# A change to a kernel

A Trainium2 kernel in Tile. Each change is traced through the code before it is run; then its result is given, and at the end why.

## The reference

~~~python
import numpy as np
import jax
import jax.numpy as jnp
def _softmax(x, axis=-1):
    return jax.nn.softmax(x, axis=axis)
def _gelu(x):
    return jax.nn.gelu(x, approximate=True)
def _silu(x):
    return jax.nn.silu(x)
def _sigmoid(x):
    return jax.nn.sigmoid(x)
def _layernorm(x, axis=-1, eps=1e-5):
    m = jnp.mean(x, axis=axis, keepdims=True)
    v = jnp.var(x, axis=axis, keepdims=True)
    return (x - m) / jnp.sqrt(v + eps)
def _scatter_add(tgt, idx, src, axis=0):
    return tgt.at[idx].add(src)
def _segment_sum(src, seg, n):
    return jax.ops.segment_sum(src, seg, n)
kernel_name = 'mk_conv_seq_d1_conv_nchw128_649724'
def setup_inputs(seed: int = 0):
    np.random.seed(seed)
    _w = jnp.asarray
    def _rec_inputs():
        import jax
        import jax.numpy as jnp
        _gk = jax.random.key(seed)
        x = -0.0003482 + 1 * jax.random.normal(jax.random.fold_in(_gk, 1), (16, 128, 96, 96), jnp.float32)
        return x
    x = _rec_inputs()
    def _L0_conv_setup():
        import jax, jax.numpy as jnp
        import numpy as np
        from jax import lax
        B, C, H, W = (16, 128, 96, 96)
        HEADS = 8
        HEAD_DIM = C // HEADS
        HID = 4 * C
        EPS = 1e-05
        def _layernorm(x, w, b):
            mu = jnp.mean(x, axis=-1, keepdims=True)
            var = jnp.mean(jnp.square(x - mu), axis=-1, keepdims=True)
            return (x - mu) / jnp.sqrt(var + EPS) * w + b
        def _l2norm(x):
            n = jnp.sqrt(jnp.sum(jnp.square(x), axis=-1, keepdims=True))
            return x / jnp.maximum(n, 1e-12)
        def _attention(xn, wq, wk, wv, wp):
            b, h, w, c = xn.shape
            q = xn @ wq.T
            k = xn @ wk.T
            v = xn @ wv.T
            def split(t):
                return t.reshape(b, h * w, HEADS, HEAD_DIM).transpose(0, 2, 3, 1)
            q, k, v = (split(q), split(k), split(v))
            q = _l2norm(q)
            k = _l2norm(k)
            scale = HEAD_DIM ** (-0.5)
            attn = jnp.einsum('bhcn,bhdn->bhcd', q, k) * scale
            attn = jax.nn.softmax(attn, axis=-1)
            out = jnp.einsum('bhcd,bhdn->bhcn', attn, v)
            out = out.transpose(0, 3, 1, 2).reshape(b, h, w, c)
            return out @ wp.T
        def _ffn(xn_nchw, w_in, w_dw, w_out):
            h1 = jnp.einsum('bchw,oc->bohw', xn_nchw, w_in[:, :, 0, 0])
            h2 = lax.conv_general_dilated(h1, w_dw, window_strides=(1, 1), padding=((1, 1), (1, 1)), dimension_numbers=('NCHW', 'OIHW', 'NCHW'), feature_group_count=HID)
            h3 = jax.nn.gelu(h2, approximate=False)
            return jnp.einsum('bchw,oc->bohw', h3, w_out[:, :, 0, 0])
        key = jax.random.key(seed)
        ks = jax.random.split(key, 12)
        def lin(k, o, i):
            return (jax.random.normal(k, (o, i), jnp.float32) / np.sqrt(i)).astype(jnp.float32)
        return {'x': jax.random.normal(ks[0], (B, C, H, W), jnp.float32), 'ln1_w': jnp.ones((C,), jnp.float32), 'ln1_b': jnp.zeros((C,), jnp.float32), 'wq': lin(ks[1], C, C), 'wk': lin(ks[2], C, C), 'wv': lin(ks[3], C, C), 'wp': lin(ks[4], C, C), 'ln2_w': jnp.ones((C,), jnp.float32), 'ln2_b': jnp.zeros((C,), jnp.float32), 'w_in': (jax.random.normal(ks[5], (HID, C, 1, 1), jnp.float32) / np.sqrt(C)).astype(jnp.float32), 'w_dw': (jax.random.normal(ks[6], (HID, 1, 3, 3), jnp.float32) / 3.0).astype(jnp.float32), 'w_out': (jax.random.normal(ks[7], (C, HID, 1, 1), jnp.float32) / np.sqrt(HID)).astype(jnp.float32)}
    _L0_conv_all = _L0_conv_setup()
    _L0_conv_in = {k: v for k, v in _L0_conv_all.items() if k in ('ln1_w', 'ln1_b', 'wq', 'wk', 'wv', 'wp', 'ln2_w', 'ln2_b', 'w_in', 'w_dw', 'w_out', )}
    del _L0_conv_all
    return {
        "x": x,
        "L0_conv_ln1_w": _L0_conv_in["ln1_w"],
        "L0_conv_ln1_b": _L0_conv_in["ln1_b"],
        "L0_conv_wq": _L0_conv_in["wq"],
        "L0_conv_wk": _L0_conv_in["wk"],
        "L0_conv_wv": _L0_conv_in["wv"],
        "L0_conv_wp": _L0_conv_in["wp"],
        "L0_conv_ln2_w": _L0_conv_in["ln2_w"],
        "L0_conv_ln2_b": _L0_conv_in["ln2_b"],
        "L0_conv_w_in": _L0_conv_in["w_in"],
        "L0_conv_w_dw": _L0_conv_in["w_dw"],
        "L0_conv_w_out": _L0_conv_in["w_out"],
    }
def reference(x, L0_conv_ln1_w, L0_conv_ln1_b, L0_conv_wq, L0_conv_wk, L0_conv_wv, L0_conv_wp, L0_conv_ln2_w, L0_conv_ln2_b, L0_conv_w_in, L0_conv_w_dw, L0_conv_w_out):
    import jax
    import jax.numpy as jnp
    def _L0_conv_ref(x, ln1_w, ln1_b, wq, wk, wv, wp, ln2_w, ln2_b, w_in, w_dw, w_out):
        import jax, jax.numpy as jnp
        import numpy as np
        from jax import lax
        B, C, H, W = (16, 128, 96, 96)
        HEADS = 8
        HEAD_DIM = C // HEADS
        HID = 4 * C
        EPS = 1e-05
        def _layernorm(x, w, b):
            mu = jnp.mean(x, axis=-1, keepdims=True)
            var = jnp.mean(jnp.square(x - mu), axis=-1, keepdims=True)
            return (x - mu) / jnp.sqrt(var + EPS) * w + b
        def _l2norm(x):
            n = jnp.sqrt(jnp.sum(jnp.square(x), axis=-1, keepdims=True))
            return x / jnp.maximum(n, 1e-12)
        def _attention(xn, wq, wk, wv, wp):
            b, h, w, c = xn.shape
            q = xn @ wq.T
            k = xn @ wk.T
            v = xn @ wv.T
            def split(t):
                return t.reshape(b, h * w, HEADS, HEAD_DIM).transpose(0, 2, 3, 1)
            q, k, v = (split(q), split(k), split(v))
            q = _l2norm(q)
            k = _l2norm(k)
            scale = HEAD_DIM ** (-0.5)
            attn = jnp.einsum('bhcn,bhdn->bhcd', q, k) * scale
            attn = jax.nn.softmax(attn, axis=-1)
            out = jnp.einsum('bhcd,bhdn->bhcn', attn, v)
            out = out.transpose(0, 3, 1, 2).reshape(b, h, w, c)
            return out @ wp.T
        def _ffn(xn_nchw, w_in, w_dw, w_out):
            h1 = jnp.einsum('bchw,oc->bohw', xn_nchw, w_in[:, :, 0, 0])
            h2 = lax.conv_general_dilated(h1, w_dw, window_strides=(1, 1), padding=((1, 1), (1, 1)), dimension_numbers=('NCHW', 'OIHW', 'NCHW'), feature_group_count=HID)
            h3 = jax.nn.gelu(h2, approximate=False)
            return jnp.einsum('bchw,oc->bohw', h3, w_out[:, :, 0, 0])
        x_hwc = x.transpose(0, 2, 3, 1)
        xn1 = _layernorm(x_hwc, ln1_w, ln1_b)
        attn_out = _attention(xn1, wq, wk, wv, wp)
        x = x + attn_out.transpose(0, 3, 1, 2)
        x_hwc = x.transpose(0, 2, 3, 1)
        xn2 = _layernorm(x_hwc, ln2_w, ln2_b).transpose(0, 3, 1, 2)
        x = x + _ffn(xn2, w_in, w_dw, w_out)
        return x
    def _gn(v, G=32, eps=1e-5):
        B_, C_, H_, W_ = v.shape
        g = v.reshape(B_, G, C_ // G, H_, W_)
        m = jnp.mean(g, axis=(2, 3, 4), keepdims=True)
        s = jnp.var(g, axis=(2, 3, 4), keepdims=True)
        return ((g - m) / jnp.sqrt(s + eps)).reshape(v.shape)
    def _ln_c(v, eps=1e-6):
        m = jnp.mean(v, axis=1, keepdims=True)
        s = jnp.var(v, axis=1, keepdims=True)
        return (v - m) / jnp.sqrt(s + eps)
    def _ln_t(v, eps=1e-5):
        m = jnp.mean(v, axis=-1, keepdims=True)
        s = jnp.var(v, axis=-1, keepdims=True)
        return (v - m) / jnp.sqrt(s + eps)
    def _to_tokens(v):
        B_, C_, H_, W_ = v.shape
        return v.reshape(B_, C_, H_ * W_).transpose(0, 2, 1)
    def _from_tokens(t, like):
        B_, C_, H_, W_ = like.shape
        return t.transpose(0, 2, 1).reshape(B_, C_, H_, W_)
    x = _L0_conv_ref(x, L0_conv_ln1_w, L0_conv_ln1_b, L0_conv_wq, L0_conv_wk, L0_conv_wv, L0_conv_wp, L0_conv_ln2_w, L0_conv_ln2_b, L0_conv_w_in, L0_conv_w_dw, L0_conv_w_out)
    return x
~~~

## The kernel

This version passes the check below.

~~~python
from contextlib import ExitStack
import concourse.bass as bass
import concourse.tile as tile
from concourse import mybir
from concourse.masks import make_block_diagonal, make_identity
from concourse._compat import with_exitstack
F32 = mybir.dt.float32
AF = mybir.ActivationFunctionType
ALU = mybir.AluOpType
AX = mybir.AxisListType
PSUM = bass.MemoryType.PSUM
HEADS = 8
EPS = 1e-5
UR = 4
BR = 12
PE_CHUNK = 3
@with_exitstack
def tile_restormer_block(
    ctx: ExitStack,
    tc: tile.TileContext,
    x: bass.AP,
    ln1_w: bass.AP,
    ln1_b: bass.AP,
    wq: bass.AP,
    wk: bass.AP,
    wv: bass.AP,
    wp: bass.AP,
    ln2_w: bass.AP,
    ln2_b: bass.AP,
    w_in: bass.AP,
    w_dw: bass.AP,
    w_out: bass.AP,
    out: bass.AP,
):
    nc = tc.nc
    B, C, H, W = x.shape
    P = 128
    HID = w_in.shape[0]
    NCH = HID // P
    NB, NU, UPB = H // BR, H // UR, BR // UR
    UT = UR * W
    TPU = UT // P
    NTOK = H * W
    HP, WP = H + 2, W + 2
    D = C // HEADS
    assert C == P and UT % P == 0 and H % BR == 0 and NCH == 4
    xv = x.rearrange("b c h w -> b c (h w)")
    ov = out.rearrange("b c h w -> b c (h w)")
    const = ctx.enter_context(tc.tile_pool(name="const", bufs=1))
    xpool = ctx.enter_context(tc.tile_pool(name="xpool", bufs=2 * NB))
    p_tr = ctx.enter_context(tc.tile_pool(name="p_tr", bufs=2, space=PSUM))
    p_h = ctx.enter_context(tc.tile_pool(name="p_h", bufs=3, space=PSUM))
    p_o = ctx.enter_context(tc.tile_pool(name="p_o", bufs=2, space=PSUM))
    p_g = ctx.enter_context(tc.tile_pool(name="p_g", bufs=1, space=PSUM))
    xbs = {}
    def load(i):
        for b in range(NB):
            load_band(i, b)
    def load_band(i, b):
        t = xpool.tile([P, BR * W], F32, tag="xb", name=f"xb_{i}_{b}")
        nc.sync.dma_start(out=t, in_=xv[i, :, b * BR * W : (b + 1) * BR * W])
        xbs[i, b] = t
    ident = const.tile([P, P], F32, name="ident")
    make_identity(nc, ident)
    blocks = const.tile([P, P], F32, name="blocks")
    make_block_diagonal(nc, blocks, D)
    ones = const.tile([P, 1], F32, name="ones")
    nc.gpsimd.memset(ones, 1.0)
    mhalf = const.tile([P, 4], F32, name="mhalf")
    nc.gpsimd.memset(mhalf, -0.5)
    def column(v, name):
        t = const.tile([P, 1], F32, name=name)
        nc.scalar.dma_start(out=t, in_=v.rearrange("(c o) -> c o", o=1))
        return t
    w1, b1 = column(ln1_w, "w1"), column(ln1_b, "b1")
    w2, b2 = column(ln2_w, "w2"), column(ln2_b, "b2")
    wv_sb = const.tile([P, P], F32, name="wv_sb")
    nc.scalar.dma_start(out=wv_sb, in_=wv)
    dw = const.tile([P, NCH, 9], F32, name="dw")
    nc.scalar.dma_start(out=dw, in_=w_dw.rearrange("(n p) o kh kw -> p n (o kh kw)", p=P))
    wqkT = const.tile([P, 2 * P], F32, name="wqkT")
    cqk = const.tile([1, 2 * P], F32, name="cqk")
    wpT = const.tile([P, P], F32, name="wpT")
    winT = const.tile([P, NCH - 1, P], F32, name="winT")
    woutT = const.tile([P, NCH, P], F32, name="woutT")
    comp = const.tile([P, 9, P], F32, name="comp")
    for b in range(NB):
        load_band(0, b)
    with tc.tile_pool(name="setup", bufs=1) as sp, tc.tile_pool(name="setup2", bufs=2) as sp2:
        wqk_sb = sp.tile([P, 2, P], F32, name="wqk_sb")
        nc.scalar.dma_start(out=wqk_sb[:, 0, :], in_=wq)
        nc.scalar.dma_start(out=wqk_sb[:, 1, :], in_=wk)
        wp_sb = sp.tile([P, P], F32, name="wp_sb")
        nc.scalar.dma_start(out=wp_sb, in_=wp)
        win_sb = sp.tile([P, NCH, P], F32, name="win_sb")
        nc.scalar.dma_start(out=win_sb, in_=w_in.rearrange("(n p) c kh kw -> p n (c kh kw)", p=P))
        wout_sb = sp.tile([P, HID], F32, name="wout_sb")
        nc.scalar.dma_start(out=wout_sb, in_=w_out.rearrange("c j kh kw -> c (j kh kw)"))
        def transposed(dst, src):
            pt = p_tr.tile([P, P], F32, tag="tr", name="pt")
            nc.tensor.transpose(pt, src, ident)
            nc.vector.tensor_copy(dst, pt)
        wqkT0 = sp.tile([P, 2 * P], F32, name="wqkT0")
        for z in range(2):
            transposed(wqkT0[:, z * P : (z + 1) * P], wqk_sb[:, z, :])
        nc.vector.tensor_scalar(wqkT, wqkT0, w1, None, ALU.mult)
        pc = p_tr.tile([1, 2 * P], F32, tag="tr", name="pc")
        nc.tensor.matmul(pc, lhsT=b1, rhs=wqkT0, start=True, stop=True)
        nc.vector.tensor_copy(cqk, pc)
        transposed(wpT, wp_sb)
        for n in range(NCH):
            if n != PE_CHUNK:
                transposed(winT[:, n, :], win_sb[:, n, :])
            transposed(woutT[:, n, :], wout_sb[:, n * P : (n + 1) * P])
        for t in range(9):
            wt = sp2.tile([P, P], F32, tag="wt", name="wt")
            nc.vector.tensor_scalar(
                wt, win_sb[:, PE_CHUNK, :], dw[:, PE_CHUNK, t : t + 1], None, ALU.mult
            )
            transposed(comp[:, t, :], wt)
    pad = ctx.enter_context(tc.tile_pool(name="pad", bufs=1))
    xns = [pad.tile([P, HP, WP], F32, tag=f"xn{k}", name=f"xn{k}") for k in range(min(B, 2))]
    for xn in xns:
        nc.gpsimd.memset(xn[:, 0, :], 0.0)
        nc.gpsimd.memset(xn[:, HP - 1, :], 0.0)
        nc.gpsimd.memset(xn[:, 1 : HP - 1, 0:1], 0.0)
        nc.gpsimd.memset(xn[:, 1 : HP - 1, WP - 1 : WP], 0.0)
    small = ctx.enter_context(tc.tile_pool(name="small", bufs=4))
    xhp = ctx.enter_context(tc.tile_pool(name="xhp", bufs=3))
    att = ctx.enter_context(tc.tile_pool(name="att", bufs=1))
    keep = ctx.enter_context(tc.tile_pool(name="keep", bufs=2))
    h1p = ctx.enter_context(tc.tile_pool(name="h1p", bufs=2))
    h3p = ctx.enter_context(tc.tile_pool(name="h3p", bufs=5))
    def interior(i, u):
        return xns[i % 2][:, 1 + u * UR : 1 + (u + 1) * UR, 1 : 1 + W]
    def rows(t):
        return t.rearrange("p (r w) -> p r w", w=W)
    def x_unit(i, u):
        b, s = divmod(u, UPB)
        return xbs[i, b][:, s * UT : (s + 1) * UT]
    def normalised(xt, name):
        pT = p_tr.tile([P, TPU, P], F32, tag="tr", name=f"pT_{name}")
        for j in range(TPU):
            nc.tensor.transpose(pT[:, j, :], xt[:, j * P : (j + 1) * P], ident)
        st = small.tile([P, TPU, 6], F32, tag="st", name=f"st_{name}")
        mv = small.tile([P, TPU, 2], F32, tag="mv", name=f"mv_{name}")
        for j in range(TPU):
            nc.vector.bn_stats(st[:, j, :], pT[:, j, :])
            nc.vector.bn_aggr(mv[:, j, :], st[:, j, :])
        ve = small.tile([P, TPU], F32, tag="ve", name=f"ve_{name}")
        nc.vector.tensor_scalar(ve, mv[:, :, 1], EPS, None, ALU.add)
        rstd = small.tile([P, TPU], F32, tag="rstd", name=f"rstd_{name}")
        nc.gpsimd.tensor_tensor(rstd, ve, mhalf[:, :TPU], ALU.pow)
        nb = small.tile([P, TPU], F32, tag="nb", name=f"nb_{name}")
        nc.vector.scalar_tensor_tensor(nb, mv[:, :, 0], -1.0, rstd, ALU.mult, ALU.mult)
        zT = xhp.tile([P, TPU, P], F32, tag="zT", name=f"zT_{name}")
        for j in range(TPU):
            nc.scalar.activation(
                zT[:, j, :], pT[:, j, :], AF.Identity,
                bias=nb[:, j : j + 1], scale=rstd[:, j : j + 1],
            )
        pB = p_tr.tile([P, UT], F32, tag="tr", name=f"pB_{name}")
        for j in range(TPU):
            nc.tensor.transpose(pB[:, j * P : (j + 1) * P], zT[:, j, :], ident)
        return zT, pB
    grams, sums, mats = {}, {}, {}
    def ln1_unit(i, u):
        if u == 0:
            grams[i] = p_g.tile([P, P], F32, tag="g", name=f"g_{i}")
            sums[i] = keep.tile([P, NU], F32, tag="sums", name=f"sums_{i}")
        zT, pB = normalised(x_unit(i, u), f"a{i}_{u}")
        for j in range(TPU):
            nc.tensor.matmul(
                grams[i], lhsT=zT[:, j, :], rhs=zT[:, j, :],
                start=(u == 0 and j == 0), stop=(u == NU - 1 and j == TPU - 1),
            )
        nc.scalar.activation(
            interior(i, u), rows(pB), AF.Identity, accum_out=sums[i][:, u : u + 1]
        )
    def attention(i):
        def sb(shape, tag, pool=att):
            return pool.tile(shape, F32, tag=tag, name=f"{tag}_{i}")
        def ps(shape, tag):
            return p_tr.tile(shape, F32, tag="tr", name=f"{tag}_{i}")
        s = sb([P, 1], "s")
        nc.vector.tensor_reduce(s, sums[i], AX.X, ALU.add)
        g = sb([P, P], "gsb")
        nc.vector.tensor_copy(g, grams[i])
        ps_s = ps([1, P], "ps_s")
        nc.tensor.matmul(ps_s, lhsT=s, rhs=ident, start=True, stop=True)
        srow = sb([1, P], "srow")
        nc.vector.tensor_copy(srow, ps_s)
        ps_u = ps([P, 2 * P], "ps_u")
        nc.tensor.matmul(ps_u, lhsT=g, rhs=wqkT, start=True, stop=False)
        nc.tensor.matmul(ps_u, lhsT=srow, rhs=cqk, start=False, stop=True)
        u = sb([P, 2 * P], "u")
        nc.vector.tensor_copy(u, ps_u)
        ps_r = ps([1, 2 * P], "ps_r")
        nc.tensor.matmul(ps_r, lhsT=s, rhs=wqkT, start=True, stop=True)
        srqk = sb([1, 2 * P], "srqk")
        nc.vector.scalar_tensor_tensor(srqk, cqk, float(NTOK), ps_r, ALU.mult, ALU.add)
        prod = sb([P, 2 * P], "prod")
        nc.vector.tensor_mul(prod, u, wqkT)
        prow = sb([1, 2 * P], "prow")
        nc.vector.tensor_mul(prow, srqk, cqk)
        ps_n = ps([P, 2], "ps_n")
        for z in range(2):
            zs = slice(z * P, (z + 1) * P)
            nc.tensor.matmul(ps_n[:, z : z + 1], lhsT=prod[:, zs], rhs=ones, start=True, stop=False)
            nc.tensor.matmul(
                ps_n[:, z : z + 1], lhsT=prow[:, zs], rhs=ones[0:1, :], start=False, stop=True
            )
        n2 = sb([P, 2], "n2")
        nc.vector.tensor_scalar(n2, ps_n, 1e-24, None, ALU.max)
        rn = sb([P, 2], "rn")
        nc.gpsimd.tensor_tensor(rn, n2, mhalf[:, :2], ALU.pow)
        rq = sb([P, 1], "rq")
        nc.vector.tensor_scalar(rq, rn[:, 0:1], float(D) ** -0.5, None, ALU.mult)
        ps_kq = ps([P, P], "ps_kq")
        nc.tensor.matmul(ps_kq, lhsT=u[:, P:], rhs=wqkT[:, :P], start=True, stop=False)
        nc.tensor.matmul(ps_kq, lhsT=srqk[:, P:], rhs=cqk[:, :P], start=False, stop=True)
        kq = sb([P, P], "kq")
        nc.vector.tensor_scalar(kq, ps_kq, rn[:, 1:2], None, ALU.mult)
        ps_qk = ps([P, P], "ps_qk")
        nc.tensor.transpose(ps_qk, kq, ident)
        e = sb([P, P], "e")
        nc.scalar.activation(e, ps_qk, AF.Exp, scale=rq)
        em = sb([P, P], "em")
        nc.vector.tensor_mul(em, e, blocks)
        den = sb([P, 1], "den")
        nc.vector.tensor_reduce(den, em, AX.X, ALU.add)
        rden = sb([P, 1], "rden")
        nc.vector.reciprocal(rden, den)
        a = sb([P, P], "a")
        nc.vector.tensor_scalar(a, em, rden, None, ALU.mult)
        ps_y = ps([P, P], "ps_y")
        nc.tensor.matmul(ps_y, lhsT=a, rhs=wpT, start=True, stop=True)
        y = sb([P, P], "y")
        nc.vector.tensor_copy(y, ps_y)
        ps_m = ps([P, P], "ps_m")
        nc.tensor.matmul(ps_m, lhsT=wv_sb, rhs=y, start=True, stop=True)
        mT = sb([P, P], "mT")
        nc.vector.tensor_copy(mT, ps_m)
        mwT = sb([P, P], "mwT", keep)
        nc.vector.tensor_scalar(mwT, ps_m, w1, None, ALU.mult)
        ps_d = ps([P, 1], "ps_d")
        nc.tensor.matmul(ps_d, lhsT=mT, rhs=b1, start=True, stop=True)
        d = sb([P, 1], "d", keep)
        nc.vector.tensor_copy(d, ps_d)
        mats[i] = mwT, d
    def ln2_unit(i, u):
        mwT, d = mats[i]
        pm = p_h.tile([P, UT], F32, tag="h", name=f"pm_{i}_{u}")
        nc.tensor.matmul(rows(pm), lhsT=mwT, rhs=interior(i, u), start=True, stop=True)
        xt = x_unit(i, u)
        nc.vector.scalar_tensor_tensor(xt, pm, d, xt, ALU.add, ALU.add)
        _, pB = normalised(xt, f"b{i}_{u}")
        nc.scalar.activation(interior(i, u), rows(pB), AF.Identity, bias=b2, scale=w2)
    def ffn_band(i, b):
        xn = xns[i % 2]
        r0 = b * BR
        hs = []
        for n in range(NCH):
            h3 = h3p.tile([P, BR, W], F32, tag="h3", name=f"h3_{i}_{b}_{n}")
            hs.append(h3)
            if n == PE_CHUNK:
                for s in range(UPB):
                    pc = p_h.tile([P, UR, W], F32, tag="h", name=f"pc_{i}_{b}_{s}")
                    for t in range(9):
                        dy, dx = divmod(t, 3)
                        r = r0 + s * UR + dy
                        nc.tensor.matmul(
                            pc, lhsT=comp[:, t, :], rhs=xn[:, r : r + UR, dx : dx + W],
                            start=(t == 0), stop=(t == 8),
                        )
                    nc.scalar.activation(h3[:, s * UR : (s + 1) * UR, :], pc, AF.Gelu)
                continue
            h1 = h1p.tile([P, BR + 2, WP], F32, tag="h1", name=f"h1_{i}_{b}_{n}")
            for r in range(0, BR + 2, 5):
                k = min(5, BR + 2 - r)
                ph = p_h.tile([P, k, WP], F32, tag="h", name=f"ph_{i}_{b}_{n}_{r}")
                nc.tensor.matmul(
                    ph, lhsT=winT[:, n, :], rhs=xn[:, r0 + r : r0 + r + k, :],
                    start=True, stop=True,
                )
                nc.scalar.copy(h1[:, r : r + k, :], ph)
            nc.scalar.activation(h3, h1[:, 0:BR, 0:W], AF.Copy, scale=dw[:, n, 0:1])
            for t in range(1, 9):
                dy, dx = divmod(t, 3)
                nc.vector.scalar_tensor_tensor(
                    h3, h1[:, dy : dy + BR, dx : dx + W], dw[:, n, t : t + 1], h3,
                    ALU.mult, ALU.add,
                )
            nc.scalar.activation(h3, h3, AF.Gelu)
        xb = xbs[i, b]
        for s in range(UPB):
            po = p_o.tile([P, UT], F32, tag="o", name=f"po_{i}_{b}_{s}")
            order = [PE_CHUNK] + [n for n in range(NCH) if n != PE_CHUNK]
            for k, n in enumerate(order):
                nc.tensor.matmul(
                    rows(po), lhsT=woutT[:, n, :], rhs=hs[n][:, s * UR : (s + 1) * UR, :],
                    start=(k == 0), stop=(k == NCH - 1),
                )
            xt = x_unit(i, s + b * UPB)
            nc.vector.tensor_add(xt, po, xt)
        nc.sync.dma_start(out=ov[i, :, r0 * W : (r0 + BR) * W], in_=xb)
    if B > 1:
        load(1)
    for u in range(NU):
        ln1_unit(0, u)
    attention(0)
    for u in range(2 * UPB):
        ln2_unit(0, u)
    ahead = NU // (NB - 2)
    for i in range(B):
        for b in range(NB):
            if i + 1 < B:
                for u in range(b * ahead, min(NU, (b + 1) * ahead)):
                    ln1_unit(i + 1, u)
                if b == NB - 2:
                    attention(i + 1)
            ffn_band(i, b)
            if i + 2 < B:
                load_band(i + 2, b)
            if b + 2 < NB:
                for u in range((b + 2) * UPB, (b + 3) * UPB):
                    ln2_unit(i, u)
            elif i + 1 < B:
                for u in range((b + 2 - NB) * UPB, (b + 3 - NB) * UPB):
                    ln2_unit(i + 1, u)
_INS = ['x', 'L0_conv_ln1_w', 'L0_conv_ln1_b', 'L0_conv_wq', 'L0_conv_wk', 'L0_conv_wv', 'L0_conv_wp',
        'L0_conv_ln2_w', 'L0_conv_ln2_b', 'L0_conv_w_in', 'L0_conv_w_dw', 'L0_conv_w_out']
def kernel(**inputs):
    import numpy as _np
    import concourse.bacc as _bacc
    import concourse.tile as _tile
    from concourse import mybir as _mybir
    from concourse.bass_utils import run_bass_kernel_spmd as _run
    nc = _bacc.Bacc("TRN2", target_bir_lowering=False, num_devices=1)
    arrays, args = {}, []
    for name in _INS:
        a = _np.ascontiguousarray(inputs[name])
        arrays[f"in_{name}_dram"] = a
        args.append(nc.dram_tensor(f"in_{name}_dram", a.shape, _mybir.dt.from_np(a.dtype), kind="ExternalInput").ap())
    args.append(nc.dram_tensor("out_0_dram", inputs["x"].shape, _mybir.dt.float32, kind="ExternalOutput").ap())
    with _tile.TileContext(nc) as tc:
        tile_restormer_block(tc, *args)
    r = _run(nc, [arrays], core_ids=[0])
    return r.results[0]["out_0_dram"]
~~~

## The check

Each version is built for the chip and then run in the instruction-level simulator with its race detector on. The run must end, and the outputs must be finite and agree with the reference within bounds. A version can fail by a data race, a semaphore race, a deadlock, NaN or inf, wrong values, a read of memory that it has not written, or a refusal by the build. The simulator fills memory that was never written with NaN and refuses most reads of bytes that still belong to an earlier tile. Tile gives a tile its slot at its first write; tiles of one tag take their slots in the order in which the code first writes them, while other ready work may be reordered; a deadlock over slots is found when the kernel is built.

## Change 1, to the kernel above

~~~diff
--- before.py
+++ after.py
@@ -47,15 +47,12 @@
     xv = x.rearrange("b c h w -> b c (h w)")
     ov = out.rearrange("b c h w -> b c (h w)")
     const = ctx.enter_context(tc.tile_pool(name="const", bufs=1))
-    xpool = ctx.enter_context(tc.tile_pool(name="xpool", bufs=2 * NB))
+    xpool = ctx.enter_context(tc.tile_pool(name="xpool", bufs=NB + 5))
     p_tr = ctx.enter_context(tc.tile_pool(name="p_tr", bufs=2, space=PSUM))
     p_h = ctx.enter_context(tc.tile_pool(name="p_h", bufs=3, space=PSUM))
     p_o = ctx.enter_context(tc.tile_pool(name="p_o", bufs=2, space=PSUM))
     p_g = ctx.enter_context(tc.tile_pool(name="p_g", bufs=1, space=PSUM))
     xbs = {}
-    def load(i):
-        for b in range(NB):
-            load_band(i, b)
     def load_band(i, b):
         t = xpool.tile([P, BR * W], F32, tag="xb", name=f"xb_{i}_{b}")
         nc.sync.dma_start(out=t, in_=xv[i, :, b * BR * W : (b + 1) * BR * W])
@@ -130,7 +127,7 @@
     att = ctx.enter_context(tc.tile_pool(name="att", bufs=1))
     keep = ctx.enter_context(tc.tile_pool(name="keep", bufs=2))
     h1p = ctx.enter_context(tc.tile_pool(name="h1p", bufs=2))
-    h3p = ctx.enter_context(tc.tile_pool(name="h3p", bufs=5))
+    h3p = ctx.enter_context(tc.tile_pool(name="h3p", bufs=2 * NCH))
     def interior(i, u):
         return xns[i % 2][:, 1 + u * UR : 1 + (u + 1) * UR, 1 : 1 + W]
     def rows(t):
@@ -256,78 +253,95 @@
         nc.vector.scalar_tensor_tensor(xt, pm, d, xt, ALU.add, ALU.add)
         _, pB = normalised(xt, f"b{i}_{u}")
         nc.scalar.activation(interior(i, u), rows(pB), AF.Identity, bias=b2, scale=w2)
+    def by_taps(i, b, n, h3):
+        xn, r0 = xns[i % 2], b * BR
+        h1 = h1p.tile([P, BR + 2, WP], F32, tag="h1", name=f"h1_{i}_{b}_{n}")
+        for r in range(0, BR + 2, 5):
+            k = min(5, BR + 2 - r)
+            ph = p_h.tile([P, k, WP], F32, tag="h", name=f"ph_{i}_{b}_{n}_{r}")
+            nc.tensor.matmul(
+                ph, lhsT=winT[:, n, :], rhs=xn[:, r0 + r : r0 + r + k, :], start=True, stop=True
+            )
+            nc.scalar.copy(h1[:, r : r + k, :], ph)
+        nc.scalar.activation(h3, h1[:, 0:BR, 0:W], AF.Copy, scale=dw[:, n, 0:1])
+        for t in range(1, 9):
+            dy, dx = divmod(t, 3)
+            nc.vector.scalar_tensor_tensor(
+                h3, h1[:, dy : dy + BR, dx : dx + W], dw[:, n, t : t + 1], h3, ALU.mult, ALU.add
+            )
+        nc.scalar.activation(h3, h3, AF.Gelu)
+    def by_matmuls(i, b, s, h3):
+        xn = xns[i % 2]
+        pc = p_h.tile([P, UR, W], F32, tag="h", name=f"pc_{i}_{b}_{s}")
+        for t in range(9):
+            dy, dx = divmod(t, 3)
+            r = b * BR + s * UR + dy
+            nc.tensor.matmul(
+                pc, lhsT=comp[:, t, :], rhs=xn[:, r : r + UR, dx : dx + W],
+                start=(t == 0), stop=(t == 8),
+            )
+        nc.scalar.activation(h3[:, s * UR : (s + 1) * UR, :], pc, AF.Gelu)
+    def ffn_out(i, b, s, hs):
+        po = p_o.tile([P, UT], F32, tag="o", name=f"po_{i}_{b}_{s}")
+        order = [PE_CHUNK] + [n for n in range(NCH) if n != PE_CHUNK]
+        for k, n in enumerate(order):
+            nc.tensor.matmul(
+                rows(po), lhsT=woutT[:, n, :], rhs=hs[n][:, s * UR : (s + 1) * UR, :],
+                start=(k == 0), stop=(k == NCH - 1),
+            )
+        xt = x_unit(i, s + b * UPB)
+        nc.vector.tensor_add(xt, po, xt)
+        if s == UPB - 1:
+            nc.sync.dma_start(out=ov[i, :, b * BR * W : (b + 1) * BR * W], in_=xbs[i, b])
     def ffn_band(i, b):
-        xn = xns[i % 2]
-        r0 = b * BR
-        hs = []
-        for n in range(NCH):
-            h3 = h3p.tile([P, BR, W], F32, tag="h3", name=f"h3_{i}_{b}_{n}")
-            hs.append(h3)
-            if n == PE_CHUNK:
-                for s in range(UPB):
-                    pc = p_h.tile([P, UR, W], F32, tag="h", name=f"pc_{i}_{b}_{s}")
-                    for t in range(9):
-                        dy, dx = divmod(t, 3)
-                        r = r0 + s * UR + dy
-                        nc.tensor.matmul(
-                            pc, lhsT=comp[:, t, :], rhs=xn[:, r : r + UR, dx : dx + W],
-                            start=(t == 0), stop=(t == 8),
-                        )
-                    nc.scalar.activation(h3[:, s * UR : (s + 1) * UR, :], pc, AF.Gelu)
-                continue
-            h1 = h1p.tile([P, BR + 2, WP], F32, tag="h1", name=f"h1_{i}_{b}_{n}")
-            for r in range(0, BR + 2, 5):
-                k = min(5, BR + 2 - r)
-                ph = p_h.tile([P, k, WP], F32, tag="h", name=f"ph_{i}_{b}_{n}_{r}")
-                nc.tensor.matmul(
-                    ph, lhsT=winT[:, n, :], rhs=xn[:, r0 + r : r0 + r + k, :],
-                    start=True, stop=True,
-                )
-                nc.scalar.copy(h1[:, r : r + k, :], ph)
-            nc.scalar.activation(h3, h1[:, 0:BR, 0:W], AF.Copy, scale=dw[:, n, 0:1])
-            for t in range(1, 9):
-                dy, dx = divmod(t, 3)
-                nc.vector.scalar_tensor_tensor(
-                    h3, h1[:, dy : dy + BR, dx : dx + W], dw[:, n, t : t + 1], h3,
-                    ALU.mult, ALU.add,
-                )
-            nc.scalar.activation(h3, h3, AF.Gelu)
-        xb = xbs[i, b]
-        for s in range(UPB):
-            po = p_o.tile([P, UT], F32, tag="o", name=f"po_{i}_{b}_{s}")
-            order = [PE_CHUNK] + [n for n in range(NCH) if n != PE_CHUNK]
-            for k, n in enumerate(order):
-                nc.tensor.matmul(
-                    rows(po), lhsT=woutT[:, n, :], rhs=hs[n][:, s * UR : (s + 1) * UR, :],
-                    start=(k == 0), stop=(k == NCH - 1),
-                )
-            xt = x_unit(i, s + b * UPB)
-            nc.vector.tensor_add(xt, po, xt)
-        nc.sync.dma_start(out=ov[i, :, r0 * W : (r0 + BR) * W], in_=xb)
-    if B > 1:
-        load(1)
+        hs = [
+            h3p.tile([P, BR, W], F32, tag="h3", name=f"h3_{i}_{b}_{n}") for n in range(NCH)
+        ]
+        taps = [n for n in range(NCH) if n != PE_CHUNK]
+        hidden = []
+        for k in range(UPB):
+            hidden.append(lambda n=taps[k]: by_taps(i, b, n, hs[n]))
+            hidden.append(lambda k=k: by_matmuls(i, b, k, hs[PE_CHUNK]))
+        return hidden, [lambda s=s: ffn_out(i, b, s, hs) for s in range(UPB)]
     for u in range(NU):
         ln1_unit(0, u)
     attention(0)
     for u in range(2 * UPB):
         ln2_unit(0, u)
     ahead = NU // (NB - 2)
+    loaded = {i: 0 for i in range(1, B)}
+    def load_until(i, n):
+        while i < B and loaded[i] < min(n, NB):
+            load_band(i, loaded[i])
+            loaded[i] += 1
+    load_until(1, 2)
+    outs = []
     for i in range(B):
         for b in range(NB):
+            beside = []
             if i + 1 < B:
+                load_until(i + 1, -(-(b + 2) * ahead // UPB))
                 for u in range(b * ahead, min(NU, (b + 1) * ahead)):
-                    ln1_unit(i + 1, u)
+                    beside.append(lambda u=u: ln1_unit(i + 1, u))
                 if b == NB - 2:
-                    attention(i + 1)
-            ffn_band(i, b)
-            if i + 2 < B:
-                load_band(i + 2, b)
-            if b + 2 < NB:
-                for u in range((b + 2) * UPB, (b + 3) * UPB):
-                    ln2_unit(i, u)
-            elif i + 1 < B:
-                for u in range((b + 2 - NB) * UPB, (b + 3 - NB) * UPB):
-                    ln2_unit(i + 1, u)
+                    beside.append(lambda: attention(i + 1))
+            i2, b2 = (i, b + 2) if b + 2 < NB else (i + 1, b + 2 - NB)
+            if i2 < B:
+                for u in range(b2 * UPB, (b2 + 1) * UPB):
+                    beside.append(lambda u=u, i2=i2: ln2_unit(i2, u))
+            hidden, next_outs = ffn_band(i, b)
+            steps = hidden + outs
+            outs = next_outs
+            done = 0
+            for k, step in enumerate(steps):
+                step()
+                until = -(-(k + 1) * len(beside) // len(steps))
+                while done < until:
+                    beside[done]()
+                    done += 1
+        load_until(i + 2, 2)
+    for step in outs:
+        step()
 _INS = ['x', 'L0_conv_ln1_w', 'L0_conv_ln1_b', 'L0_conv_wq', 'L0_conv_wk', 'L0_conv_wv', 'L0_conv_wp',
         'L0_conv_ln2_w', 'L0_conv_ln2_b', 'L0_conv_w_in', 'L0_conv_w_dw', 'L0_conv_w_out']
 def kernel(**inputs):
~~~

### Trace

1. The hunks in diff order.
 - `xpool` goes from `2 * NB` = 16 to `NB + 5` = 13 slots of tag "xb", and `load` is removed.
 - `h3p` goes from 5 to `2 * NCH` = 8 slots of tag "h3".
 - `ffn_band` is split into `by_taps` (h1, p_h, h3), `by_matmuls` (p_h, h3) and `ffn_out` (p_o, xb, output DMA). It now returns closures.
 - The main loop gains `loaded`, `load_until`, `beside`, `steps` and delayed `outs`. It also binds new names `i2, b2`, used for the look-ahead `ln2_unit` calls.

2. Space. One xb tile is 12 * 96 * 4 = 4608 bytes per partition, and so is one h3 tile. Three xb slots go (-13824) and three h3 slots come (+13824). The growth is exactly 0 bytes, and no PSUM pool changes size. The total of the passing version holds.

3. Do 13 xb slots deadlock? NB = 8, NU = 24, UPB = 3, ahead = 24 // 6 = 4.
 - Image 0 takes 8 slots and `load_until(1, 2)` makes 10.
 - At i=0, b=0 the bound is ceil(8/3) = 3, so 11 tiles. At b=1 it is 4, so 12.
 - At b=2 it is ceil(16/3) = 6, so 14 tiles. This needs xb_0_0 free, and its output DMA was emitted by `outs` during b=1.
 - At b=3 there are 15 tiles, and xb_0_1 left during b=2. At b=4 there are 16, and xb_0_2 left during b=3.
 - After b=7, `load_until(2, 2)` makes 18, needing five freed; band 4 left during b=5.
 - At i=1, b=0 there are 19, needing xb_0_5, which left at b=6.
 Every required release precedes its load in the code, so no cycle forms.

4. Is each x band loaded before `ln1_unit` reads it? At b=0, units 0 to 3 need bands 0 and 1, and three are loaded. At b=2, units 8 to 11 need bands 2 and 3, and six are loaded. At b=5, units 20 to 23 need bands 6 and 7, and all eight were loaded at b=4. For i=15, `i + 1 < B` is false. `load_until(16, 2)` stops at `i < B` before indexing `loaded`. Covered.

5. h3 slots. First writes come in the order n=0, n=3, n=1, n=2. Band 0 uses four slots and band 1 the other four. Band 2 needs band 0's tiles, last read by `ffn_out(0, 0, s, hs)` in `steps` of band 1. `outs` is emitted before band 2's first h3 write, so eight slots suffice. `taps` has three entries and UPB is 3, so all four chunks are produced.

6. Does the interleaving move a write of xn ahead of a reader? `by_taps(i, b, ...)` reads padded rows 12b to 12b+13. `ln2_unit` for band b+2 writes rows from 1 + 12(b+2) = 12b+25 on, which are disjoint. Row 12b+13 belongs to band b+1, normalised one step earlier. `ln1_unit(i + 1, u)` writes the other xn, whose last readers, the hidden steps of image i-1 band 7, were emitted in the previous image. Tile tracks both accesses. The delayed `ffn_out` reads h3 and xb, not xn.

7. Is anything left undone, or bound late? `until` reaches ceil(len(steps) * len(beside) / len(steps)) = len(beside) on the last step. At b=6, `beside` holds `attention(i + 1)` first and the three `ln2_unit(i + 1, ...)` after it, so `mats[i + 1]` exists. `lambda: attention(i + 1)` runs in the same trip, so i is unchanged. `n`, `k`, `s`, `u` and `i2` are bound as defaults. The final `outs` loop stores the last band.

8. The new names. The loop writes `i2, b2 = (i, b + 2) if b + 2 < NB else (i + 1, b + 2 - NB)`. Is `b2` already in use in this function? Setup has `w2, b2 = column(ln2_w, "w2"), column(ln2_b, "b2")`, where b2 is a [128, 1] SBUF tile. `ln2_unit` reads it as a free variable in `bias=b2, scale=w2`. The loop sits directly in `tile_restormer_block`, so the assignment rebinds the very variable that the closure reads, and the read happens at call time.

9. By hand. Before the loop, `ln2_unit(0, 0..5)` runs with b2 the tile, which is right. At i=0, b=0, b2 becomes the Python integer 2. `beside` then holds four ln1 units and `ln2_unit(0, 6..8)`, with six hidden steps and no outs. After the fourth step until = ceil(28/6) = 5, so `ln2_unit(0, 6)` runs and issues an Identity activation with `bias=2`, an integer where a [128, 1] operand stood. At b=1 the value is 3, at b=5 it is 7, at b=6 it is 0. No line restores the tile.

10. What becomes of `bias=2`? The Trainium skill (ScalarE: Activation LUTs) says that the engine's bias may be an immediate or a per-partition pointer. If the builder carried the integer through, xn2 of band 2 would be z * w2 + 2 where ln2_b is zero. The FFN would be fed a large offset and the output would be finite but far off. The call, however, hands the builder a bare integer for an operand used as an access pattern everywhere in this kernel. The only other non-default biases are `nb[:, j : j + 1]` columns. How the builder treats a plain integer for Identity is not printed. Refusing it, for its type or for want of a constant tensor holding 2, would come at the first such call, before any simulation.

11. Weighing. Slots, space, row ranges and closures of the new schedule hold. The rebinding of `b2` is certain on every schedule and is met while the kernel is traced, at i=0, b=0. No version of it gives the right output. A refusal of the integer bias at build is met first if it occurs; otherwise wrong values follow. The forecast is a build failure on that operand, with wrong values as the close second.

Verdict before the run: the build refuses it (chance of passing: 3 in 100).

### Result

The version gave wrong values.

~~~text
output 0 (16, 128, 96, 96): relative error 2.167e+00 (under 2e-2 is asked for); farthest at (7, 28, 92, 64): 13.673600196838379 for 0.7020483016967773
~~~

## Trying a fix

Steps 8 and 9 found it: `b2` becomes an integer. The message's 13.67 for 0.70 lies at image 7, channel 28, row 92, in band 7, where `bias=b2` was 7. The loop needs its own name, so that `ln2_unit` keeps the column.

~~~diff
--- before.py
+++ after.py
@@ -326,7 +326,7 @@
                 if b == NB - 2:
                     beside.append(lambda: attention(i + 1))
-            i2, b2 = (i, b + 2) if b + 2 < NB else (i + 1, b + 2 - NB)
+            i2, band2 = (i, b + 2) if b + 2 < NB else (i + 1, b + 2 - NB)
             if i2 < B:
-                for u in range(b2 * UPB, (b2 + 1) * UPB):
+                for u in range(band2 * UPB, (band2 + 1) * UPB):
                     beside.append(lambda u=u, i2=i2: ln2_unit(i2, u))
             hidden, next_outs = ffn_band(i, b)
~~~

With `band2` in the loop, `b2` has one binding, the column of `ln2_b`, and every `ln2_unit` call reads it. The unit ranges are the same numbers, so the order of tiles and the 13 xb and 8 h3 slots are unchanged. The failing run already got through build and simulation. The remaining risk is a second value error hidden behind the large offset; the row ranges and the delayed `ffn_out` show none. Chance of passing: 96 in 100.

The patched version passed the check.

The run confirms that the rename removes the wrong values under the same check; the patched version was not run on a chip. The patch cures the fault and adds no order. It gives up nothing of the change: the slots, the delayed `ffn_out` and the interleaving stay. Renaming the column at its setup line and in `ln2_unit` would serve too. The two changed lines were tested only together.

## Why change 1 failed

The deciding rule is Python's late binding of an enclosing variable, and the code shows both the rebinding and the read. Before the change the loop wrote its ranges out, as in `range((b + 2) * UPB, (b + 3) * UPB)`, and bound no such name. The Trainium skill (ScalarE: Activation LUTs) says that the bias may be an immediate and is added before the function, so a chip would compute the same wrong normalisation (not run).

The trace in hindsight. Steps 8 and 9 hold and decide the case. The slip is in steps 10 and 11. Step 10 had quoted the skill on immediate biases and derived "finite but far off", but then raised a refusal "for its type or for want of a constant tensor holding 2", which was a guess that the run refuted. Step 11 ranked that unseen builder behaviour first, as "a build failure on that operand".

An immediate bias is a legal operand form of the instruction, and the arithmetic was already written down, so wrong values were the better forecast. The result shows that the integer was accepted.

To carry over. When a loop body adds names in a function that also holds closures, compare each new name with every free variable those closures read at call time. Where a tile operand turns into a number that the engine may take as an immediate, work out the wrong values instead of presuming a refusal.
